# Factorization-machine interaction term plus ReLU hidden layer over gathered embedding rows

A Trainium2 kernel in raw Bass, and a series of changes to it. Each change is traced through the code, then its result is given.

The batch of 2048 is handled as 16 blocks of 128 samples, and each block as 8 quads of 4 gathers that fetch 128 embedding rows apiece through `index_now`. The tensor engine sums the gathered rows, times `weights`, into `sum_ps` and their scalar-engine squares, held in a ring of 4 slots, into `squares_ps`; it also computes the hidden layer into `hidden_ps`, one row of ones carrying the bias. The vector engine refills indices and weights for the next block, subtracts the two sums, multiplies by `w2_all` with `accum_out` into the three columns of `parts`, and reduces these to one column of `y` per block. Counting semaphores order the engines, and several start with increments from the vector engine so that block 0 finds its buffers free. After the loop the bias is added, `y` is transposed and four DMAs store it.

## The reference

~~~python
import numpy as np
import jax
import jax.numpy as jnp
def _softmax(x, axis=-1):
    return jax.nn.softmax(x, axis=axis)
def _gelu(x):
    return jax.nn.gelu(x, approximate=True)
def _silu(x):
    return jax.nn.silu(x)
def _sigmoid(x):
    return jax.nn.sigmoid(x)
def _layernorm(x, axis=-1, eps=1e-05):
    m = jnp.mean(x, axis=axis, keepdims=True)
    v = jnp.var(x, axis=axis, keepdims=True)
    return (x - m) / jnp.sqrt(v + eps)
def _scatter_add(tgt, idx, src, axis=0):
    return tgt.at[idx].add(src)
def _segment_sum(src, seg, n):
    return jax.ops.segment_sum(src, seg, n)
kernel_name = 'mk_rec_standalone_d1_rec_r8_ffe0c0'
def setup_inputs(seed: int=0):
    np.random.seed(seed)
    _w = jnp.asarray
    def _rec_inputs():
        import jax
        import jax.numpy as jnp
        _rk = jax.random.key(seed)
        r_xv = -9.80646e-05 + 1.00041 * jax.random.normal(jax.random.fold_in(_rk, 1), (2048, 32), jnp.float32)
        r_xi = jnp.stack([jax.random.randint(jax.random.fold_in(jax.random.fold_in(_rk, 2), 0), (2048,), 0, 1250, jnp.int32), jax.random.randint(jax.random.fold_in(jax.random.fold_in(_rk, 2), 1), (2048,), 0, 1250, jnp.int32), jax.random.randint(jax.random.fold_in(jax.random.fold_in(_rk, 2), 2), (2048,), 0, 1250, jnp.int32), jax.random.randint(jax.random.fold_in(jax.random.fold_in(_rk, 2), 3), (2048,), 3, 1250, jnp.int32), jax.random.randint(jax.random.fold_in(jax.random.fold_in(_rk, 2), 4), (2048,), 0, 1250, jnp.int32), jax.random.randint(jax.random.fold_in(jax.random.fold_in(_rk, 2), 5), (2048,), 0, 1250, jnp.int32), jax.random.randint(jax.random.fold_in(jax.random.fold_in(_rk, 2), 6), (2048,), 0, 1250, jnp.int32), jax.random.randint(jax.random.fold_in(jax.random.fold_in(_rk, 2), 7), (2048,), 0, 1250, jnp.int32), jax.random.randint(jax.random.fold_in(jax.random.fold_in(_rk, 2), 8), (2048,), 0, 1250, jnp.int32), jax.random.randint(jax.random.fold_in(jax.random.fold_in(_rk, 2), 9), (2048,), 0, 1250, jnp.int32), jax.random.randint(jax.random.fold_in(jax.random.fold_in(_rk, 2), 10), (2048,), 1, 1250, jnp.int32), jax.random.randint(jax.random.fold_in(jax.random.fold_in(_rk, 2), 11), (2048,), 1, 1250, jnp.int32), jax.random.randint(jax.random.fold_in(jax.random.fold_in(_rk, 2), 12), (2048,), 0, 9999, jnp.int32), jax.random.randint(jax.random.fold_in(jax.random.fold_in(_rk, 2), 13), (2048,), 0, 1250, jnp.int32), jax.random.randint(jax.random.fold_in(jax.random.fold_in(_rk, 2), 14), (2048,), 0, 1250, jnp.int32), jax.random.randint(jax.random.fold_in(jax.random.fold_in(_rk, 2), 15), (2048,), 2, 1250, jnp.int32), jax.random.randint(jax.random.fold_in(jax.random.fold_in(_rk, 2), 16), (2048,), 0, 1250, jnp.int32), jax.random.randint(jax.random.fold_in(jax.random.fold_in(_rk, 2), 17), (2048,), 0, 1250, jnp.int32), jax.random.randint(jax.random.fold_in(jax.random.fold_in(_rk, 2), 18), (2048,), 0, 1250, jnp.int32), jax.random.randint(jax.random.fold_in(jax.random.fold_in(_rk, 2), 19), (2048,), 0, 1250, jnp.int32), jax.random.randint(jax.random.fold_in(jax.random.fold_in(_rk, 2), 20), (2048,), 0, 1250, jnp.int32), jax.random.randint(jax.random.fold_in(jax.random.fold_in(_rk, 2), 21), (2048,), 0, 1250, jnp.int32), jax.random.randint(jax.random.fold_in(jax.random.fold_in(_rk, 2), 22), (2048,), 0, 1250, jnp.int32), jax.random.randint(jax.random.fold_in(jax.random.fold_in(_rk, 2), 23), (2048,), 0, 1250, jnp.int32), jax.random.randint(jax.random.fold_in(jax.random.fold_in(_rk, 2), 24), (2048,), 0, 1250, jnp.int32), jax.random.randint(jax.random.fold_in(jax.random.fold_in(_rk, 2), 25), (2048,), 1, 1250, jnp.int32), jax.random.randint(jax.random.fold_in(jax.random.fold_in(_rk, 2), 26), (2048,), 1, 1250, jnp.int32), jax.random.randint(jax.random.fold_in(jax.random.fold_in(_rk, 2), 27), (2048,), 2, 9999, jnp.int32), jax.random.randint(jax.random.fold_in(jax.random.fold_in(_rk, 2), 28), (2048,), 0, 1250, jnp.int32), jax.random.randint(jax.random.fold_in(jax.random.fold_in(_rk, 2), 29), (2048,), 0, 1250, jnp.int32), jax.random.randint(jax.random.fold_in(jax.random.fold_in(_rk, 2), 30), (2048,), 1, 1250, jnp.int32), jax.random.randint(jax.random.fold_in(jax.random.fold_in(_rk, 2), 31), (2048,), 0, 1250, jnp.int32)], axis=1)
        return (r_xv, r_xi)
    r_xv, r_xi = _rec_inputs()
    def _L0_rec_setup():
        import jax, jax.numpy as jnp
        import numpy as np
        F = 32
        V = 1250
        D = 496
        H = 1024
        OUT = 1
        B = 2048
        key = jax.random.key(seed)
        ks = jax.random.split(key, 8)
        xv = jax.random.normal(ks[0], (B, F), dtype=jnp.float32)
        xi = jax.random.randint(ks[1], (B, F), 0, V, dtype=jnp.int64)
        emb = jax.random.normal(ks[2], (F, V, D), dtype=jnp.float32) * 0.05
        W1 = jax.random.normal(ks[3], (F, H), dtype=jnp.float32) * (1.0 / np.sqrt(F))
        b1 = jax.random.normal(ks[4], (H,), dtype=jnp.float32) * 0.01
        W2 = jax.random.normal(ks[5], (H + D, OUT), dtype=jnp.float32) * (1.0 / np.sqrt(H + D))
        b2 = jax.random.normal(ks[6], (OUT,), dtype=jnp.float32) * 0.01
        return {'xv': xv, 'xi': xi, 'emb': emb, 'W1': W1, 'b1': b1, 'W2': W2, 'b2': b2}
    _L0_rec_all = _L0_rec_setup()
    _L0_rec_in = {k: v for k, v in _L0_rec_all.items() if k in ('emb', 'W1', 'b1', 'W2', 'b2')}
    del _L0_rec_all
    return {'r_xv': r_xv, 'r_xi': r_xi, 'L0_rec_emb': _L0_rec_in['emb'], 'L0_rec_W1': _L0_rec_in['W1'], 'L0_rec_b1': _L0_rec_in['b1'], 'L0_rec_W2': _L0_rec_in['W2'], 'L0_rec_b2': _L0_rec_in['b2']}
def reference(r_xv, r_xi, L0_rec_emb, L0_rec_W1, L0_rec_b1, L0_rec_W2, L0_rec_b2):
    import jax
    import jax.numpy as jnp
    def _L0_rec_ref(xv, xi, emb, W1, b1, W2, b2):
        import jax, jax.numpy as jnp
        import numpy as np
        F = 32
        V = 1250
        D = 496
        H = 1024
        OUT = 1
        B = 2048
        gathered = jax.vmap(lambda table, idx: table[idx], in_axes=(0, 1), out_axes=1)(emb, xi)
        e = gathered * xv[:, :, None]
        s = jnp.sum(e, axis=1)
        qi = 0.5 * (s * s - jnp.sum(e * e, axis=1))
        h = jax.nn.relu(xv @ W1 + b1)
        x = jnp.concatenate([qi, h], axis=1)
        return x @ W2 + b2
    y = _L0_rec_ref(r_xv, r_xi, L0_rec_emb, L0_rec_W1, L0_rec_b1, L0_rec_W2, L0_rec_b2)
    return y
_drawn_inputs = setup_inputs
def setup_inputs(seed=0):
    import zlib
    import numpy as np
    out = dict(_drawn_inputs(seed))
    spreads = {}
    factors = {'L0_rec_b1': 6.749}
    for name, (base, spread) in spreads.items():
        noise = np.random.default_rng([zlib.crc32(name.encode()), seed]).standard_normal(out[name].shape)
        drawn = base * np.exp(spread * noise) if base else spread * noise
        out[name] = jnp.asarray(drawn.astype(out[name].dtype))
    for name, factor in factors.items():
        out[name] = (out[name] * factor).astype(out[name].dtype)
    return out
~~~

## The kernel

This version passes the check below.

~~~python
from contextlib import ExitStack
import concourse.bass as bass
from concourse import mybir
ALU = mybir.AluOpType
ACT = mybir.ActivationFunctionType
F32 = mybir.dt.float32
I32 = mybir.dt.int32
P = 128
GROUPS = 4
COLS = P // GROUPS
def fm_kernel(nc, index, value, value_t, emb, w1, b1, w2, b2, out):
    fields, batch = value_t.shape
    rows, dim = emb.shape
    vocab = rows // fields
    hidden = w1.shape[1]
    per = P // fields
    blocks = batch // P
    quads = P // (GROUPS * per)
    gathers = index.shape[1]
    in_block = quads * GROUPS
    halves = hidden // 512
    squares_ring = 4
    assert per * quads == COLS and gathers == blocks * in_block and dim <= 512
    with ExitStack() as ctx:
        def sb(name, shape, dt=F32):
            return ctx.enter_context(nc.sbuf_tensor(name, shape, dt))
        def psum(name, shape):
            return ctx.enter_context(nc.psum_tensor(name, shape, F32))
        def sem(name):
            return ctx.enter_context(nc.semaphore(name))
        index_raw = sb("index_raw", [P, gathers + in_block], I32)
        index_wrap = sb("index_wrap", [P, gathers + in_block])
        values = sb("values", [P, 2, gathers + in_block])
        first_row = sb("first_row", [P, 1])
        last_row = sb("last_row", [P, 1])
        own_row = sb("own_row", [P, per])
        index_now = sb("index_now", [P, quads, GROUPS], I32)
        weights = sb("weights", [P, 2, quads, GROUPS, COLS])
        gathered = sb("gathered", [P, quads, GROUPS, dim])
        squares = sb("squares", [P, squares_ring, GROUPS, dim])
        sum_squared = sb("sum_squared", [P, dim])
        interaction = sb("interaction", [P, dim])
        weighted = sb("weighted", [P, 1 + halves, 512])
        w2_all = sb("w2_all", [P, dim + hidden])
        b2_all = sb("b2_all", [P, 1])
        w1_b1 = sb("w1_b1", [fields + 1, hidden])
        value_rows = sb("value_rows", [fields + 1, batch])
        value_now = sb("value_now", [fields + 1, P])
        parts = sb("parts", [P, 1 + halves])
        y = sb("y", [P, COLS])
        y_t = sb("y_t", [P, COLS])
        sum_ps = psum("sum_ps", [P, 512])
        squares_ps = psum("squares_ps", [P, 512])
        hidden_ps = psum("hidden_ps", [P, halves, 512])
        index_loaded = sem("index_loaded")
        values_loaded = sem("values_loaded")
        w1_loaded = sem("w1_loaded")
        w2_loaded = sem("w2_loaded")
        rows_known = sem("rows_known")
        setup = sem("setup")
        index_ready = sem("index_ready")
        weights_ready = sem("weights_ready")
        fetched = [sem(f"fetched{s}") for s in range(quads)]
        quad_issued = sem("quad_issued")
        squared = sem("squared")
        summed = sem("summed")
        quad_done = sem("quad_done")
        sum_squared_ready = sem("sum_squared_ready")
        interaction_ready = sem("interaction_ready")
        value_now_ready = sem("value_now_ready")
        hidden_ready = sem("hidden_ready")
        hidden_used = sem("hidden_used")
        parts_ready = sem("parts_ready")
        y_ready = sem("y_ready")
        y_complete = sem("y_complete")
        stored = sem("stored")
        block = ctx.enter_context(nc.Block())
        @block.sync
        def _(sp):
            sp.dma_start(index_raw[:, 0:gathers], index).then_inc(index_loaded, 16)
            sp.dma_start(values[:, 0, 0:gathers], value).then_inc(values_loaded, 16)
            sp.dma_start(w1_b1[0:fields, :], w1).then_inc(w1_loaded, 16)
            sp.dma_start(w1_b1[fields:fields + 1, :], b1).then_inc(w1_loaded, 16)
            sp.dma_start(value_rows[0:fields, :], value_t).then_inc(w1_loaded, 16)
            sp.dma_start(w2_all[:], w2.rearrange("n o -> o n").to_broadcast([P, dim + hidden])
                         ).then_inc(w2_loaded, 16)
            sp.dma_start(b2_all[:], b2.to_broadcast([P, 1])).then_inc(w2_loaded, 16)
            sp.wait_ge(y_complete, 1)
            in_order = out.rearrange("(c r k) o -> r c (k o)", r=P // COLS, k=COLS)
            for r in range(P // COLS):
                sp.dma_start(in_order[r], y_t[r * COLS:r * COLS + blocks, :]).then_inc(stored, 16)
            sp.wait_ge(stored, 16 * (P // COLS))
        @block.gpsimd
        def _(pool):
            for b in range(per):
                nc.gpsimd.iota(first_row[b * fields:(b + 1) * fields, :], [[0, 1]], base=0,
                               channel_multiplier=vocab,
                               allow_small_or_imprecise_dtypes=True).then_inc(rows_known, 1)
            with pool.Fori(0, blocks) as i:
                for s in range(quads):
                    pool.wait_ge(index_ready, i * quads + (s + 1))
                    pool.sem_inc(quad_issued, 1)
                    for j in range(GROUPS):
                        nc.gpsimd.indirect_dma_start(
                            out=gathered[:, s, j, :], out_offset=None, in_=emb,
                            in_offset=bass.IndirectOffsetOnAxis(ap=index_now[:, s, j:j + 1], axis=0),
                        ).then_inc(fetched[s], 16)
        @block.scalar
        def _(act):
            with act.Fori(0, blocks) as i:
                for s in range(quads):
                    act.wait_ge(fetched[s], i * (16 * GROUPS) + 16 * GROUPS)
                    act.wait_ge(quad_done, i * quads + (s + 1))
                    nc.scalar.activation(squares[:, s % squares_ring], gathered[:, s],
                                         ACT.Square).then_inc(squared, 1)
                act.wait_ge(summed, i + 1)
                act.wait_ge(interaction_ready, i + 1)
                nc.scalar.activation(sum_squared[:], sum_ps[:, 0:dim],
                                     ACT.Square).then_inc(sum_squared_ready, 1)
        @block.tensor
        def _(pe):
            def sum_fields(s, which, source, bank):
                for j in range(GROUPS):
                    last = nc.tensor.matmul(bank[j * COLS:(j + 1) * COLS, 0:dim],
                                            weights[:, which, s, j, :], source[:, j, :],
                                            start=(s == 0), stop=(s == quads - 1),
                                            tile_position=(0, j * COLS))
                return last
            def sum_squares(i, s):
                pe.wait_ge(squared, i * quads + (s + 1))
                if s == 0:
                    pe.wait_ge(interaction_ready, i + 1)
                last = sum_fields(s, 1, squares[:, s % squares_ring], squares_ps)
                last.then_inc(quad_done, 1)
            pe.wait_ge(w1_loaded, 48)
            with pe.Fori(0, blocks) as i:
                for s in range(quads):
                    pe.wait_ge(weights_ready, i * quads + (s + 1))
                    pe.wait_ge(fetched[s], i * (16 * GROUPS) + 16 * GROUPS)
                    if s == 0:
                        pe.wait_ge(sum_squared_ready, i + 1)
                    last = sum_fields(s, 0, gathered[:, s], sum_ps)
                    if s == quads - 1:
                        last.then_inc(summed, 1)
                    if s > 0:
                        sum_squares(i, s - 1)
                    if s == quads // 2:
                        pe.wait_ge(value_now_ready, i + 1)
                        pe.wait_ge(hidden_used, i * halves + halves)
                        for h in range(halves):
                            last = nc.tensor.matmul(hidden_ps[:, h, :], value_now[:],
                                                    w1_b1[:, h * 512:(h + 1) * 512],
                                                    start=True, stop=True)
                        last.then_inc(hidden_ready, 1)
                sum_squares(i, quads - 1)
        @block.vector
        def _(dve):
            def refill(i, s):
                at = bass.ds(i * in_block + s * GROUPS, GROUPS)
                nc.vector.tensor_scalar(index_now[:, s, :], index_wrap[:, at], first_row[:],
                                        last_row[:], ALU.max, ALU.min).then_inc(index_ready, 1)
                nc.vector.tensor_tensor(
                    weights[:, :, s, :, s * per:(s + 1) * per],
                    values[:, :, at].unsqueeze(3).to_broadcast([P, 2, GROUPS, per]),
                    own_row[:].unsqueeze(1).unsqueeze(1).to_broadcast([P, 2, GROUPS, per]),
                    ALU.mult).then_inc(weights_ready, 1)
            nc.vector.memset(weights[:], 0.0)
            nc.vector.memset(own_row[:], 0.0).then_inc(setup, 1)
            nc.vector.memset(index_wrap[:, gathers:], 0.0)
            nc.vector.memset(values[:, :, gathers:], 0.0)
            nc.vector.memset(y[:], 0.0)
            nc.vector.memset(value_rows[fields:fields + 1, :], 1.0).then_inc(setup, 1)
            dve.wait_ge(setup, 2)
            for b in range(per):
                nc.vector.memset(own_row[b * fields:(b + 1) * fields, b:b + 1], 1.0).then_inc(setup, 1)
            dve.wait_ge(rows_known, per)
            nc.vector.tensor_scalar(last_row[:], first_row[:], float(vocab - 1), None,
                                    ALU.add).then_inc(setup, 1)
            dve.wait_ge(index_loaded, 16)
            nc.vector.tensor_scalar(index_wrap[:, 0:gathers], index_raw[:, 0:gathers], 0.0,
                                    float(vocab), ALU.is_lt, ALU.mult).then_inc(setup, 1)
            dve.wait_ge(setup, 4 + per)
            nc.vector.scalar_tensor_tensor(index_wrap[:, 0:gathers], index_wrap[:, 0:gathers],
                                           first_row[:], index_raw[:, 0:gathers], ALU.add,
                                           ALU.add).then_inc(setup, 1)
            dve.wait_ge(values_loaded, 16)
            nc.vector.tensor_tensor(values[:, 1, 0:gathers], values[:, 0, 0:gathers],
                                    values[:, 0, 0:gathers], ALU.mult).then_inc(setup, 1)
            dve.wait_ge(setup, 6 + per)
            for s in range(quads):
                refill(0, s)
            dve.wait_ge(w1_loaded, 48)
            dve.wait_ge(w2_loaded, 32)
            dve.sem_inc(quad_done, squares_ring)
            dve.sem_inc(sum_squared_ready, 1)
            dve.sem_inc(interaction_ready, 1)
            dve.sem_inc(hidden_used, halves)
            dve.sem_inc(y_ready, 1)
            with dve.Fori(0, blocks) as i:
                for s in range(quads):
                    dve.wait_ge(quad_done, i * quads + (squares_ring + s + 1))
                    refill(i + 1, s)
                    if s == 0:
                        nc.vector.tensor_copy(value_now[:], value_rows[:, bass.ds(i * P, P)]
                                              ).then_inc(value_now_ready, 1)
                    if s == quads // 2 + 1:
                        dve.wait_ge(hidden_ready, i + 1)
                        dve.wait_ge(hidden_used, i * halves + halves)
                        dve.wait_ge(y_ready, i + 1)
                        for h in range(halves):
                            nc.vector.scalar_tensor_tensor(
                                weighted[:, 1 + h, :], hidden_ps[:, h, :], 0.0,
                                w2_all[:, dim + h * 512:dim + (h + 1) * 512], ALU.max, ALU.mult,
                                accum_out=parts[:, 1 + h:2 + h]).then_inc(hidden_used, 1)
                dve.wait_ge(sum_squared_ready, i + 2)
                nc.vector.tensor_tensor(interaction[:], sum_squared[:], squares_ps[:, 0:dim],
                                        ALU.subtract).then_inc(interaction_ready, 1)
                dve.wait_ge(interaction_ready, i + 2)
                nc.vector.scalar_tensor_tensor(weighted[:, 0, 0:dim], interaction[:], 0.5,
                                               w2_all[:, 0:dim], ALU.mult, ALU.mult,
                                               accum_out=parts[:, 0:1]).then_inc(parts_ready, 1)
                dve.wait_ge(parts_ready, i + 1)
                dve.wait_ge(hidden_used, i * halves + 2 * halves)
                nc.vector.tensor_reduce(y[:, bass.ds(i, 1)], parts[:], mybir.AxisListType.X,
                                        ALU.add).then_inc(y_ready, 1)
            dve.wait_ge(y_ready, blocks + 1)
            nc.vector.tensor_scalar(y[:, 0:blocks], y[:, 0:blocks], b2_all[:], None,
                                    ALU.add).then_inc(y_ready, 1)
            dve.wait_ge(y_ready, blocks + 2)
            nc.vector.transpose(y_t[:], y[:]).then_inc(y_complete, 1)
def kernel(r_xv, r_xi, L0_rec_emb, L0_rec_W1, L0_rec_b1, L0_rec_W2, L0_rec_b2):
    import numpy as np
    import concourse.bacc as bacc
    from concourse.bass_utils import run_bass_kernel_spmd
    batch, fields = r_xv.shape
    per = P // fields
    quads = COLS // per
    def by_gather(a):
        a = np.asarray(a).reshape(batch // P, GROUPS, quads, per, fields)
        return np.ascontiguousarray(a.transpose(3, 4, 0, 2, 1).reshape(P, -1))
    emb = np.asarray(L0_rec_emb)
    arrays = {
        "index": by_gather(r_xi),
        "value": by_gather(r_xv),
        "value_t": np.ascontiguousarray(np.asarray(r_xv).T),
        "emb": emb.reshape(-1, emb.shape[2]),
        "w1": np.asarray(L0_rec_W1),
        "b1": np.asarray(L0_rec_b1).reshape(1, -1),
        "w2": np.asarray(L0_rec_W2),
        "b2": np.asarray(L0_rec_b2).reshape(1, 1),
    }
    nc = bacc.Bacc("TRN2", target_bir_lowering=False, num_devices=1)
    args = [nc.dram_tensor(n, a.shape, mybir.dt.from_np(a.dtype), kind="ExternalInput").ap()
            for n, a in arrays.items()]
    out = nc.dram_tensor("out", (batch, 1), F32, kind="ExternalOutput").ap()
    fm_kernel(nc, *args, out)
    return run_bass_kernel_spmd(nc, [arrays], core_ids=[0]).results[0]["out"]
~~~

## The check

Each version is built for the chip and then run in the instruction-level simulator with its race detector on. The run must end, and the outputs must be finite and agree with the reference within bounds. A version can fail by a data race (a PSUM bank conflict among them), a semaphore race, a deadlock, NaN or inf, wrong values, a read of memory that it has not written, or a refusal by the build. The simulator fills memory that was never written with NaN and refuses most reads of bytes that still belong to an earlier tile.

## Change 1, to the kernel above

~~~diff
--- before.py
+++ after.py
@@ -220,13 +220,13 @@
                                                w2_all[:, 0:dim], ALU.mult, ALU.mult,
                                                accum_out=parts[:, 0:1]).then_inc(parts_ready, 1)
                 dve.wait_ge(parts_ready, i + 1)
-                dve.wait_ge(hidden_used, i * halves + 2 * halves)
+                dve.wait_ge(hidden_used, i * halves + halves)
                 nc.vector.tensor_reduce(y[:, bass.ds(i, 1)], parts[:], mybir.AxisListType.X,
                                         ALU.add).then_inc(y_ready, 1)
-            dve.wait_ge(y_ready, blocks + 1)
+            dve.wait_ge(y_ready, blocks)
             nc.vector.tensor_scalar(y[:, 0:blocks], y[:, 0:blocks], b2_all[:], None,
                                     ALU.add).then_inc(y_ready, 1)
-            dve.wait_ge(y_ready, blocks + 2)
+            dve.wait_ge(y_ready, blocks + 1)
             nc.vector.transpose(y_t[:], y[:]).then_inc(y_complete, 1)
 def kernel(r_xv, r_xi, L0_rec_emb, L0_rec_W1, L0_rec_b1, L0_rec_W2, L0_rec_b2):
     import numpy as np
~~~

The vector engine's last wait on `hidden_used` in each block drops by `halves`, and the two `y_ready` waits after the loop drop by one, while the starting increments stay. Two things are to be checked: whether `tensor_reduce` starts only after the block's own `accum_out` writes to `parts` are complete, and whether the bias add and `transpose` each wait for the last preceding write of `y`.

Each block's two hidden products add 2 to `hidden_used`, which starts at 2. After blocks 0 to i − 1 it already holds 2 + 2i, so `dve.wait_ge(hidden_used, i * halves + halves)` needs nothing from block i. In front of the reduction also stands `dve.wait_ge(parts_ready, i + 1)`, raised by the product with `interaction`. That op is behind both hidden products on the vector engine's strict FIFO, so the `accum_out` writes are covered.

`y_ready` starts at 1, and 16 reductions add 1 each. `dve.wait_ge(y_ready, blocks)` asks for 16, reached once blocks 0 to 14 are reduced. Block 15's `tensor_reduce` writes column 15, and the very next vector op, the bias add, reads `y[:, 0:blocks]`. The Trainium skill, "VectorE: DVE Perf Modes", says the pipeline flush does not make such a same-engine read safe without a semaphore.

A second fault follows: `dve.wait_ge(y_ready, blocks + 1)` asks for 17, which 1 + 16 reductions reach without the bias add. The bias add precedes `transpose`, so its read of `y` races first.

Verdict: it fails with a data race.

Result: the version failed with a data race.

~~~text
RaceCondition: Single-core race (core 0)
READ(y) without proper synchronization with prior op WRITE(y) which is DVE instruction #382, but this READ is only synchronized with DVE instructions through #381.
Prior Instruction I-582 : DVE TensorReduce out=[dt.float32@y_set:R[DVE_tmp_585][[32, 128], [1, 1]]] in=[dt.float32@parts_set:[[3, 128], [1, 3]]] op=AluOpType.add axis=AxisListType.X  update:S[y_ready]++1
Current Instruction I-590 : DVE TensorScalarPtr wait:S[y_ready]>=16 out=[dt.float32@y_set:[[32, 128], [1, 16]]] in=[dt.float32@y_set:[[32, 128], [1, 16]], dt.float32@b2_all_set:[[1, 128], [1, 1]]] op0=AluOpType.add reverse0=False op1=AluOpType.bypass reverse1=False apply_transpose=False is_tensor_scalar_addr=False is_scalar_tensor_tensor=False is_tensor_tensor_scan=False negate_second_output=False  update:S[y_ready]++1
~~~

## Change 2, to the kernel above

~~~diff
--- before.py
+++ after.py
@@ -99,7 +99,7 @@
             with pool.Fori(0, blocks) as i:
                 for s in range(quads):
                     pool.wait_ge(index_ready, i * quads + (s + 1))
-                    pool.sem_inc(quad_issued, 1)
+                    pool.wait_ge(rows_known, per)
                     for j in range(GROUPS):
                         nc.gpsimd.indirect_dma_start(
                             out=gathered[:, s, j, :], out_offset=None, in_=emb,
@@ -114,7 +114,7 @@
                     nc.scalar.activation(squares[:, s % squares_ring], gathered[:, s],
                                          ACT.Square).then_inc(squared, 1)
                 act.wait_ge(summed, i + 1)
-                act.wait_ge(interaction_ready, i + 1)
+                act.wait_ge(interaction_ready, i)
                 nc.scalar.activation(sum_squared[:], sum_ps[:, 0:dim],
                                      ACT.Square).then_inc(sum_squared_ready, 1)
         @block.tensor
@@ -129,7 +129,7 @@
             def sum_squares(i, s):
                 pe.wait_ge(squared, i * quads + (s + 1))
                 if s == 0:
-                    pe.wait_ge(interaction_ready, i + 1)
+                    pe.wait_ge(interaction_ready, i)
                 last = sum_fields(s, 1, squares[:, s % squares_ring], squares_ps)
                 last.then_inc(quad_done, 1)
             pe.wait_ge(w1_loaded, 48)
@@ -138,7 +138,7 @@
                     pe.wait_ge(weights_ready, i * quads + (s + 1))
                     pe.wait_ge(fetched[s], i * (16 * GROUPS) + 16 * GROUPS)
                     if s == 0:
-                        pe.wait_ge(sum_squared_ready, i + 1)
+                        pe.wait_ge(sum_squared_ready, i)
                     last = sum_fields(s, 0, gathered[:, s], sum_ps)
                     if s == quads - 1:
                         last.then_inc(summed, 1)
@@ -146,7 +146,7 @@
                         sum_squares(i, s - 1)
                     if s == quads // 2:
                         pe.wait_ge(value_now_ready, i + 1)
-                        pe.wait_ge(hidden_used, i * halves + halves)
+                        pe.wait_ge(hidden_used, i * halves)
                         for h in range(halves):
                             last = nc.tensor.matmul(hidden_ps[:, h, :], value_now[:],
                                                     w1_b1[:, h * 512:(h + 1) * 512],
@@ -192,10 +192,6 @@
             dve.wait_ge(w1_loaded, 48)
             dve.wait_ge(w2_loaded, 32)
             dve.sem_inc(quad_done, squares_ring)
-            dve.sem_inc(sum_squared_ready, 1)
-            dve.sem_inc(interaction_ready, 1)
-            dve.sem_inc(hidden_used, halves)
-            dve.sem_inc(y_ready, 1)
             with dve.Fori(0, blocks) as i:
                 for s in range(quads):
                     dve.wait_ge(quad_done, i * quads + (squares_ring + s + 1))
@@ -205,28 +201,28 @@
                                               ).then_inc(value_now_ready, 1)
                     if s == quads // 2 + 1:
                         dve.wait_ge(hidden_ready, i + 1)
-                        dve.wait_ge(hidden_used, i * halves + halves)
-                        dve.wait_ge(y_ready, i + 1)
+                        dve.wait_ge(hidden_used, i * halves)
+                        dve.wait_ge(y_ready, i)
                         for h in range(halves):
                             nc.vector.scalar_tensor_tensor(
                                 weighted[:, 1 + h, :], hidden_ps[:, h, :], 0.0,
                                 w2_all[:, dim + h * 512:dim + (h + 1) * 512], ALU.max, ALU.mult,
                                 accum_out=parts[:, 1 + h:2 + h]).then_inc(hidden_used, 1)
-                dve.wait_ge(sum_squared_ready, i + 2)
+                dve.wait_ge(sum_squared_ready, i + 1)
                 nc.vector.tensor_tensor(interaction[:], sum_squared[:], squares_ps[:, 0:dim],
                                         ALU.subtract).then_inc(interaction_ready, 1)
-                dve.wait_ge(interaction_ready, i + 2)
+                dve.wait_ge(interaction_ready, i + 1)
                 nc.vector.scalar_tensor_tensor(weighted[:, 0, 0:dim], interaction[:], 0.5,
                                                w2_all[:, 0:dim], ALU.mult, ALU.mult,
                                                accum_out=parts[:, 0:1]).then_inc(parts_ready, 1)
                 dve.wait_ge(parts_ready, i + 1)
-                dve.wait_ge(hidden_used, i * halves + 2 * halves)
+                dve.wait_ge(hidden_used, i * halves + halves)
                 nc.vector.tensor_reduce(y[:, bass.ds(i, 1)], parts[:], mybir.AxisListType.X,
                                         ALU.add).then_inc(y_ready, 1)
-            dve.wait_ge(y_ready, blocks + 1)
+            dve.wait_ge(y_ready, blocks)
             nc.vector.tensor_scalar(y[:, 0:blocks], y[:, 0:blocks], b2_all[:], None,
                                     ALU.add).then_inc(y_ready, 1)
-            dve.wait_ge(y_ready, blocks + 2)
+            dve.wait_ge(y_ready, blocks + 1)
             nc.vector.transpose(y_t[:], y[:]).then_inc(y_complete, 1)
 def kernel(r_xv, r_xi, L0_rec_emb, L0_rec_W1, L0_rec_b1, L0_rec_W2, L0_rec_b2):
     import numpy as np
~~~

The starting increments of `sum_squared_ready`, `interaction_ready`, `hidden_used` and `y_ready` go, their waits are lowered, and the pool's `quad_issued` increment becomes a `rows_known` wait. Two things are to be checked: whether the pool's new wait is always met and no wait needs `quad_issued`, and whether every wait on the four semaphores falls by exactly the amount its starting increment supplied.

The pool issues `per` = 4 `iota` instructions, each with `.then_inc(rows_known, 1)`, ahead of its loop. The count reaches 4 and stays there, so `pool.wait_ge(rows_known, per)` is met on all 128 trips. `quad_issued` is now named only where it is allocated, so no wait depends on it.

The starting amounts were 1, 1, 2 and 1. `sum_squared_ready` has two waits, now `i` on the tensor engine and `i + 1` on the vector engine, each down by 1. `interaction_ready` has three, now `i`, `i` and `i + 1`, each down by 1. `hidden_used` has three, now `i * halves` twice and `i * halves + halves` once, each down by 2. `y_ready` has three, now `i`, `blocks` and `blocks + 1`, each down by 1.

Every wait therefore demands the same completed instructions as before. In block 0 the reuse waits ask for 0, and those buffers have no earlier user. The loads remain ordered by `pe.wait_ge(w1_loaded, 48)` and `dve.wait_ge(w2_loaded, 32)`.

Verdict: it passes the check.

Result: the version passed the check.

## Change 3, to the kernel above

~~~diff
--- before.py
+++ after.py
@@ -212,10 +212,10 @@
                                 weighted[:, 1 + h, :], hidden_ps[:, h, :], 0.0,
                                 w2_all[:, dim + h * 512:dim + (h + 1) * 512], ALU.max, ALU.mult,
                                 accum_out=parts[:, 1 + h:2 + h]).then_inc(hidden_used, 1)
-                dve.wait_ge(sum_squared_ready, i + 2)
+                dve.wait_ge(sum_squared_ready, i + 1)
                 nc.vector.tensor_tensor(interaction[:], sum_squared[:], squares_ps[:, 0:dim],
                                         ALU.subtract).then_inc(interaction_ready, 1)
-                dve.wait_ge(interaction_ready, i + 2)
+                dve.wait_ge(interaction_ready, i + 1)
                 nc.vector.scalar_tensor_tensor(weighted[:, 0, 0:dim], interaction[:], 0.5,
                                                w2_all[:, 0:dim], ALU.mult, ALU.mult,
                                                accum_out=parts[:, 0:1]).then_inc(parts_ready, 1)
~~~

The vector engine's waits on `sum_squared_ready` and `interaction_ready` around the subtraction go from `i + 2` to `i + 1`, with both starting increments kept. Two things are to be checked: whether the subtraction reads `sum_squared` only after the current block's `ACT.Square` has written it, and whether the product with `w2_all` reads `interaction` only after the current block's subtraction is complete.

`sum_squared_ready` starts at 1, and each block's `ACT.Square` of `sum_ps` adds 1, so block i's result is counted at i + 2. The wait now asks for i + 1; in block 0 that is 1, which the starting increment supplies alone. The nearest other wait is `quad_done` at s = 7, which asks for 12 in block 0: 4 to start and 8 quads. It covers the scalar engine's eight squares of gathered rows. The write of `sum_squared` is that engine's ninth activation, issued behind them and counted only in `sum_squared_ready`. The subtraction can thus read `sum_squared` while that write is unfinished or not begun.

`interaction_ready` also starts at 1, and the subtraction of block i raises it to i + 2. `dve.wait_ge(interaction_ready, i + 1)` is met before that, so the product with `w2_all`, the next vector op, reads `interaction` with no semaphore behind the write. This second fault comes after the subtraction in program order, so the unordered read of `sum_squared` in block 0 is met first.

Verdict: it fails with a data race.

Result: the version failed with a data race.

~~~text
RaceCondition: Single-core race (core 0)
READ(sum_squared) without proper synchronization with prior op WRITE(sum_squared) which is Activation instruction #9, but this READ is only synchronized with Activation instructions through #8.
Prior Instruction I-265 : ACT Activation wait:S[interaction_ready]>=R[Activation_tmp_261] out=[dt.float32@sum_squared_set:[[496, 128], [1, 496]]] in=[dt.float32@sum_ps_set:[[512, 128], [1, 496]], 0, 1, 0] func=ActivationFunctionType.Square  update:S[sum_squared_ready]++1
Current Instruction I-575 : DVE TensorTensor wait:S[sum_squared_ready]>=R[DVE_tmp_456] out=[dt.float32@interaction_set:[[496, 128], [1, 496]]] in=[dt.float32@sum_squared_set:[[496, 128], [1, 496]], dt.float32@squares_ps_set:[[512, 128], [1, 496]]] op=AluOpType.subtract  update:S[interaction_ready]++1
~~~

## Change 4, to the kernel above

~~~diff
--- before.py
+++ after.py
@@ -146,7 +146,7 @@
                         sum_squares(i, s - 1)
                     if s == quads // 2:
                         pe.wait_ge(value_now_ready, i + 1)
-                        pe.wait_ge(hidden_used, i * halves + halves)
+                        pe.wait_ge(hidden_used, i * halves)
                         for h in range(halves):
                             last = nc.tensor.matmul(hidden_ps[:, h, :], value_now[:],
                                                     w1_b1[:, h * 512:(h + 1) * 512],
@@ -220,13 +220,13 @@
                                                w2_all[:, 0:dim], ALU.mult, ALU.mult,
                                                accum_out=parts[:, 0:1]).then_inc(parts_ready, 1)
                 dve.wait_ge(parts_ready, i + 1)
-                dve.wait_ge(hidden_used, i * halves + 2 * halves)
+                dve.wait_ge(hidden_used, i * halves + halves)
                 nc.vector.tensor_reduce(y[:, bass.ds(i, 1)], parts[:], mybir.AxisListType.X,
                                         ALU.add).then_inc(y_ready, 1)
-            dve.wait_ge(y_ready, blocks + 1)
+            dve.wait_ge(y_ready, blocks)
             nc.vector.tensor_scalar(y[:, 0:blocks], y[:, 0:blocks], b2_all[:], None,
                                     ALU.add).then_inc(y_ready, 1)
-            dve.wait_ge(y_ready, blocks + 2)
+            dve.wait_ge(y_ready, blocks + 1)
             nc.vector.transpose(y_t[:], y[:]).then_inc(y_complete, 1)
 def kernel(r_xv, r_xi, L0_rec_emb, L0_rec_W1, L0_rec_b1, L0_rec_W2, L0_rec_b2):
     import numpy as np
~~~

The waits on `hidden_used` before the hidden matmuls and before `tensor_reduce` drop by `halves`, and the two `y_ready` waits after the loop drop by one; the starting increments stay. Two things are to be checked: whether the matmuls overwrite `hidden_ps` only after the previous block's reads of it, and whether `tensor_reduce`, the bias add and `transpose` each wait for the writes they read.

`hidden_used` starts at 2 and gains 2 per block, so `pe.wait_ge(hidden_used, i * halves)` covers only the products through block i − 2. The line before it is `pe.wait_ge(value_now_ready, i + 1)`. Its increment comes from block i's `tensor_copy`, which stands behind block i − 1's hidden products on the vector engine's FIFO. The matmuls also follow `sum_squares(i, 0)`, whose `interaction_ready` wait of i + 1 needs block i − 1's subtraction, likewise behind them. `hidden_ps` is overwritten only after it has been read.

Before `tensor_reduce`, `parts_ready` at i + 1 needs this block's `interaction` product, issued after both hidden products, so `parts` is covered. `y_ready` starts at 1; after 15 reductions it is 16, which satisfies `dve.wait_ge(y_ready, blocks)`. Block 15's reduction may still be writing column 15 when the bias add, the next vector op, reads all 16 columns.

`transpose` has a second fault: its wait of 17 equals 1 + 16 reductions and leaves out the bias add. The bias add comes earlier, so the race on `y` arises there.

Verdict: it fails with a data race.

Result: the version failed with a data race.

~~~text
RaceCondition: Single-core race (core 0)
READ(y) without proper synchronization with prior op WRITE(y) which is DVE instruction #382, but this READ is only synchronized with DVE instructions through #381.
Prior Instruction I-580 : DVE TensorReduce out=[dt.float32@y_set:R[DVE_tmp_583][[32, 128], [1, 1]]] in=[dt.float32@parts_set:[[3, 128], [1, 3]]] op=AluOpType.add axis=AxisListType.X  update:S[y_ready]++1
Current Instruction I-588 : DVE TensorScalarPtr wait:S[y_ready]>=16 out=[dt.float32@y_set:[[32, 128], [1, 16]]] in=[dt.float32@y_set:[[32, 128], [1, 16]], dt.float32@b2_all_set:[[1, 128], [1, 1]]] op0=AluOpType.add reverse0=False op1=AluOpType.bypass reverse1=False apply_transpose=False is_tensor_scalar_addr=False is_scalar_tensor_tensor=False is_tensor_tensor_scan=False negate_second_output=False  update:S[y_ready]++1
~~~

## Change 5, on top of change 2

This one passes the check and is taken as given; later changes start from it.

~~~diff
--- before.py
+++ after.py
@@ -99,7 +99,7 @@
             with pool.Fori(0, blocks) as i:
                 for s in range(quads):
                     pool.wait_ge(index_ready, i * quads + (s + 1))
-                    pool.wait_ge(rows_known, per)
+                    pool.sem_inc(quad_issued, 1)
                     for j in range(GROUPS):
                         nc.gpsimd.indirect_dma_start(
                             out=gathered[:, s, j, :], out_offset=None, in_=emb,
~~~

## Change 6, on top of change 5

~~~diff
--- before.py
+++ after.py
@@ -216,7 +216,6 @@
                                                w2_all[:, 0:dim], ALU.mult, ALU.mult,
                                                accum_out=parts[:, 0:1]).then_inc(parts_ready, 1)
                 dve.wait_ge(parts_ready, i + 1)
-                dve.wait_ge(hidden_used, i * halves + halves)
                 nc.vector.tensor_reduce(y[:, bass.ds(i, 1)], parts[:], mybir.AxisListType.X,
                                         ALU.add).then_inc(y_ready, 1)
             dve.wait_ge(y_ready, blocks)
~~~

The vector engine's wait on `hidden_used` just before `tensor_reduce` is removed, leaving the `parts_ready` wait in front of it. Two things are to be checked: whether the next block's writes to `weighted` and `parts` stay ordered after this block's accesses, and whether the remaining waits order `tensor_reduce` after the `accum_out` writes to the hidden columns of `parts`.

In the version it starts from, the semaphores here start at 0. Before block i's hidden products stand `dve.wait_ge(hidden_used, i * halves)` and `dve.wait_ge(y_ready, i)`. The first needs all 2i earlier products, so their writes to `weighted` and `parts` are complete; the second needs the reductions of blocks 0 to i − 1, so `parts` has been read. Column 0 of both is rewritten later still, after the previous block's `parts_ready` wait of i.

Within block i the hidden products run at s = 5. Behind them on the vector engine come the refills at s = 6 and 7, four ops, then the subtraction and the `interaction` product. Only that product raises `parts_ready`, once per block, so `dve.wait_ge(parts_ready, i + 1)` waits for an op six places behind the second hidden product.

The Trainium skill, "VectorE: DVE Perf Modes", says that a semaphore or one intervening vector op removes the same-engine read-after-write hazard. The `parts_ready` wait lies between these writes and `tensor_reduce`, so all three columns of `parts` are ready.

Verdict: it passes the check.

Result: the version passed the check.
